# A change to a kernel

A Trainium2 kernel in raw Bass. Each change is traced through the code before it is run; then its result is given, and at the end why.

## The inputs

The reference program's inputs, by name, type and shape:

~~~text
L0_attn_x: float32 [8, 256, 128]
L0_attn_Wq: float32 [128, 128]
L0_attn_bq: float32 [128]
L0_attn_Wk: float32 [128, 128]
L0_attn_bk: float32 [128]
L0_attn_Wv: float32 [128, 128]
L0_attn_bv: float32 [128]
L0_attn_Wo: float32 [128, 128]
L0_attn_bo: float32 [128]
L0_ffn_gate_w: float32 [16, 128]
L0_ffn_w1: float32 [16, 128, 512]
L0_ffn_w2: float32 [16, 512, 128]
L1_attn_Wq: float32 [128, 128]
L1_attn_bq: float32 [128]
L1_attn_Wk: float32 [128, 128]
L1_attn_bk: float32 [128]
L1_attn_Wv: float32 [128, 128]
L1_attn_bv: float32 [128]
L1_attn_Wo: float32 [128, 128]
L1_attn_bo: float32 [128]
L1_ffn_W1: float32 [128, 512]
L1_ffn_b1: float32 [512]
L1_ffn_W2: float32 [512, 128]
L1_ffn_b2: float32 [128]
~~~

## The kernel

This version passes the check below. Parts that the changes do not touch are left out, as marked.

~~~python
from contextlib import ExitStack
import concourse.bass as bass
from concourse import mybir
F32 = mybir.dt.float32
BF16 = mybir.dt.bfloat16
U32 = mybir.dt.uint32
ALU = mybir.AluOpType
ACT = mybir.ActivationFunctionType
AX_X = mybir.AxisListType.X
P = 128
BATCH, SEQ, DM = 8, 256, 128
HEADS = 16
HD = DM // HEADS
HV = HD + 1
TILES = BATCH * SEQ // P
TOKENS = TILES * P
CH = 4
CHUNKS = TILES // CH
CT = CH * P
KT = SEQ // P
GROUPS = 4
JH = HEADS // GROUPS
ITERS = BATCH * GROUPS
VW = JH * HV
TOPU = 27
ROUNDS = 4
MASKED = 1024.0
SCALE = HD ** -0.5
EPS = 1e-5
NEG = -3.0e38
EXPERTS, HID = 16, 512
HC = HID // P
CAP = 160
CAPH = CAP // 2
SLOTS = EXPERTS * CAP
RING = 8
XB = 4
ER = TILES * EXPERTS
PARTS = 3
STACK = PARTS * PARTS * HD
def build(nc, x, w0, bqk0, bv0, bo0, gate, w1, w2, w5, bqk1, bv1, bo1, ffw1, ffb1, ffw2, ffb2,
          ident_d, neg_ident_d, hmask_d, cos_d, sin_d, triu_d, rev_d, spill_d, out):
    with ExitStack() as ctx:
        def sb(name, shape, dt=F32):
            return ctx.enter_context(nc.sbuf_tensor(name, shape, dt))
        def sem(name):
            return ctx.enter_context(nc.semaphore(name))
        def pair(name):
            return [sem(f"{name}0"), sem(f"{name}1")]
        dispatched = nc.dram_tensor("dispatched", (SLOTS + TOKENS, DM), F32, kind="Internal").ap()
        parts_d = nc.dram_tensor("parts_d", (BATCH, 2, PARTS, HD, HEADS * SEQ), BF16, kind="Internal").ap()
        expert_out = nc.dram_tensor("expert_out", (SLOTS, DM), F32, kind="Internal").ap()
# ... lines 53 to 115 left out
        ps = ctx.enter_context(nc.psum_tensor("ps", [P, 8, 512], F32))
# ... lines 117 to 172 left out
        def ps_T(m):
            return ps[:, m % 2, :]
        ps_out, ps_down = ps[:, 2, :], ps[:, 3, :]
        def ps_logits(c):
            return ps[:, 4 + c % 2, 0:CH * EXPERTS]
        ps_scores0 = ps[:, 2:4, :].rearrange("p a (b n) -> p (a b) n", b=KT)
        def ps_scores(hp):
            return ps[:, 2 * hp:2 * hp + 2, :].rearrange("p a (b n) -> p (a b) n", b=KT)
        ps_o = ps[:, 6, 0:SEQ]
        ps_ctx = ps[:, 7, 0:SEQ]
        def staggered(a, b):
            order = [(a, 0), (a, 1)] + [e for c in range(2, CHUNKS) for e in ((a, c), (b, c - 2))]
            return order + [(b, CHUNKS - 2), (b, CHUNKS - 1)]
# ... lines 186 to 189 left out
        AT = {e: m for m, e in enumerate(IN0 + OUT0 + IN1 + OUT1)}
        NORMS = {"qkv0": 0, "gates": 1, "qkv1": 2, "mlp": 3}
        @block.sync
        def _(sp):
# ... lines 194 to 213 left out
            def load_rows(i, s):
                e0 = i * RING + s * XB
                sp.dma_start(xg[:, s], dispatched[bass.ds(e0 * CAP, XB * CAP), :].rearrange("(a p) d -> p a d", p=CAPH))\
                    .then_inc(xg_in[s], 16)
            def store_rows(i, r):
                e = i * RING + r
                sp.wait_ge(y_saved, i * RING + r + 1)
                sp.dma_start(expert_out[bass.ds(e * CAP, CAP), :].rearrange("(a p) d -> p a d", p=CAPH), y_sb[:, r])\
                    .then_inc(y_out, 16)
# ... lines 223 to 231 left out
            for c in range(CHUNKS):
                sp.wait_ge(part_made, PARTS * (c + 1))
                for b in (2 * c, 2 * c + 1):
                    for a in range(PARTS):
                        for i in range(2):
                            sp.dma_start(parts_d[b, i, a].rearrange("d (h t) -> h d t", h=HEADS),
                                         parts[c % 2][:, a, i, b % 2 * SEQ:(b % 2 + 1) * SEQ]).then_inc(parts_out, 16)
                    sp.wait_ge(parts_out, 16 * 2 * PARTS * (b + 1))
                    if b >= 2:
                        sp.wait_ge(scores_done[1], 2 * GROUPS * (b - 1))
                    if b:
                        sp.wait_ge(stack_in, 16 * 4 * b)
                    rows = b % 2 * 2 * HEADS
                    for a in range(PARTS):
                        sp.dma_start(stack[a * STACK // PARTS:(a + 1) * STACK // PARTS, rows:rows + HEADS, :],
                                     parts_d[b, 0, a].unsqueeze(0).to_broadcast([PARTS, HD, HEADS * SEQ])).then_inc(stack_in, 16)
                    sp.dma_start(stack[0:STACK, rows + HEADS:rows + 2 * HEADS, :],
                                 parts_d[b, 1].rearrange("a d n -> (a d) n").unsqueeze(0).to_broadcast([PARTS, PARTS * HD, HEADS * SEQ]))\
                        .then_inc(stack_in, 16)
            with sp.Fori(0, CHUNKS) as c:
                sp.wait_ge(added, c + 1)
                sp.dma_start(out.rearrange("b (t p) d -> p (b t) d", p=P)[:, bass.ds(c * CH, CH), :],
# ... lines 254 to 256 left out
        def _(pool):
# ... lines 258 to 260 left out
            def rstd(n, c):
                pool.wait_ge(ln_step, (CH + 1) * (n * CHUNKS + c + 1))
                if n == 0 and c == 0:
                    pool.wait_ge(setup_done, 1)
                cs = slice(c * CH, (c + 1) * CH)
                nc.gpsimd.tensor_tensor(ln_rstd[:, cs], ln_ve[:, cs], neg_half[:, cs], ALU.pow).then_inc(rstd_done, 1)
            def add_bias(n, c, bias):
                pool.wait_ge(normed, CH * (n * CHUNKS + c + 1))
                xs = x_sb[:, c * CH:(c + 1) * CH, :]
                nc.gpsimd.tensor_tensor(xs, xs, bias[:].unsqueeze(1).to_broadcast([P, CH, DM]), ALU.add).then_inc(bias_added, 1)
            def spread(dst, i, it, hp):
                b, g = it // GROUPS, it % GROUPS
                src = qk_all[:, i, bass.ds(b * SEQ, SEQ)].unsqueeze(1).to_broadcast([P, 2, SEQ])
                m = hmask[:, bass.ds(g * JH + 2 * hp, 2)].unsqueeze(2).to_broadcast([P, 2, SEQ])
                return nc.gpsimd.tensor_tensor(dst[:, 2 * hp:2 * hp + 2, :], src, m, ALU.mult)
            def stage_q(it, hp):
                if it is not first:
                    pool.wait_ge(scores_done[0], 2 * it + hp - 1)
                spread(q_st, 0, it, hp).then_inc(q_staged[0], 1)
            def stack_row(it):
                return it // GROUPS % 2 * (2 * HEADS) + it % GROUPS * JH
            def stage_stacked(it, hp):
                if hp == 0:
                    pool.wait_ge(stack_in, 16 * 4 * (it // GROUPS + 1))
                if it is not first:
                    pool.wait_ge(scores_done[1], 2 * it + hp - 1)
                nc.gpsimd.tensor_copy(q_parts[:, 2 * hp:2 * hp + 2, :], stack[:, bass.ds(stack_row(it) + 2 * hp, 2), :])\
                    .then_inc(q_staged[1], 1)
            def leave(c, a):
                pool.wait_ge(part_made, PARTS * c + a + 1)
                whole = qk_all[:, :, c * CT:(c + 1) * CT] if a == 0 else left
                nc.gpsimd.tensor_tensor(left, whole, parts[c % 2][:, a], ALU.subtract).then_inc(left_made, 1)
            def stage_k(it, hp):
                if it is not first:
                    pool.wait_ge(probs_T[0], 2 * (2 * it + hp - 1))
                spread(k_st, 1, it, hp).then_inc(k_staged, 1)
            def masks(it, hp):
                n = 2 * it + hp
                pool.wait_ge(peak_done, n + 1)
                if it is not first:
                    pool.wait_ge(probs_T[0], 2 * (n - 1))
                pool.wait_ge(tops_done, 4 * n + 4)
                pool.sem_inc(mask_go, 1)
                for u in range(4):
                    nc.gpsimd.tensor_scalar(mask[:, hp, u, :], s_sb[:, hp, u, :], top[:, hp, u, TOPU - 1:TOPU], peak[:, hp, u:u + 1],
                                            ALU.is_lt, ALU.add).then_inc(masked, 1)
            def stage_v(L, it):
                b, g = it // GROUPS, it % GROUPS
                if it is not first:
                    pool.wait_ge(pv_done[L], 2 * it)
                nc.gpsimd.tensor_copy(
                    v_st[:, :, :, 0:HV],
                    v_all[:, bass.ds(b * KT, KT), bass.ds(g, 1), :].rearrange("p t a (j d) -> p t (a j) d", d=HV),
                ).then_inc(v_staged[L], 1)
            first = 0
            def serve0():
                pool.wait_ge(q_saved[0], CHUNKS)
                pool.wait_ge(k_saved[0], CHUNKS)
                pool.wait_ge(v_saved[0], TILES)
                pool.wait_ge(setup_done, 3)
                def step(it, values, following):
                    for hp in range(2):
                        if following is not None:
                            stage_q(following, hp)
                        stage_k(it, hp)
                        if values is not None and hp == 0:
                            stage_v(0, values)
                        masks(it, hp)
                stage_q(first, 0)
                stage_q(first, 1)
                step(first, None, 1)
                step(1, first, 2)
                with pool.Fori(2, ITERS - 1) as it:
                    step(it, it - 1, it + 1)
                step(ITERS - 1, ITERS - 2, None)
                stage_v(0, ITERS - 1)
            def serve1():
                pool.wait_ge(q_saved[1], CHUNKS)
                pool.wait_ge(v_saved[1], TILES)
                def step(it, values):
                    stage_stacked(it, 0)
                    stage_stacked(it, 1)
                    if values is not None:
                        stage_v(1, values)
                step(first, None)
                step(1, first)
                done = 2
                for c in range(1, CHUNKS):
                    for a in range(PARTS):
                        step(done + a, done + a - 1)
                        if a < PARTS - 1:
                            leave(c, a)
                    end = ITERS if c == CHUNKS - 1 else c * ITERS // CHUNKS
                    with pool.Fori(done + PARTS, end) as it:
                        step(it, it - 1)
                    done = end
                stage_v(1, ITERS - 1)
            for c in range(CHUNKS):
                rstd(0, c)
            pool.wait_ge(consts_in, 16 * 7)
            for c in range(CHUNKS):
                add_bias(0, c, bo_b[0])
            serve0()
            for c in range(CHUNKS):
                rstd(1, c)
            pool.wait_ge(zeroed, 16)
            pool.wait_ge(slots_ready, 2)
            for t in range(TILES):
                pool.indirect_dma_start(dispatched[:, :], bass.IndirectOffsetOnAxis(slot_idx[:, t:t + 1], 0),
                                        xn_all[:, t, :], None).then_inc(scattered, 16)
            for r in range(RING):
                pool.wait_ge(ey_done, r + 1)
                pool.dma_start(w1_ring[:, r], w1[RING + r]).then_inc(w_again[r], 16)
                pool.dma_start(w2_ring[:, r], w2[RING + r].rearrange("(c p) d -> p c d", p=P)).then_inc(w_again[r], 16)
            pool.wait_ge(y_out, 16 * EXPERTS)
            pool.wait_ge(scattered, 16 * TILES)
            for t in range(TILES):
                pool.indirect_dma_start(xn_all[:, t, :], None, expert_out[:, :],
                                        bass.IndirectOffsetOnAxis(back_idx[:, t:t + 1], 0)).then_inc(gathered[t // CH], 16)
            for c in range(CHUNKS):
                rstd(2, c)
            pool.wait_ge(late_in, 16 * 6)
            for c in range(CHUNKS):
                add_bias(2, c, bo_b[1])
                if c == 1:
                    for a in range(PARTS - 1):
                        leave(0, a)
            serve1()
            pool.wait_ge(ff_in, 16 * 4)
            for c in range(CHUNKS):
                rstd(3, c)
                if c:
                    add_bias(3, c - 1, ffb2_b)
            add_bias(3, CHUNKS - 1, ffb2_b)
        @block.scalar
        def _(act):
            def save_rowsT(use, c):
                m = AT[use, c]
                act.wait_ge(rows_T, m + 1)
                nc.scalar.activation(rowsT[:, m % 2, :], ps_T(m), ACT.Copy).then_inc(rowsT_saved, 1)
            def save_q(c):
                act.wait_ge(proj_done[0], 3 * c + 1)
                nc.scalar.activation(qk_all[:, 0, c * CT:(c + 1) * CT], ps_q, ACT.Identity, bias=bqk[0][:, 0:1]).then_inc(q_saved[0], 1)
            def save_rope_q(c):
                if c:
                    act.wait_ge(q_saved[1], c)
                for i, p in enumerate((ps_q, ps_qr)):
                    act.wait_ge(proj_done[1], 5 * c + 1 + i)
                    nc.scalar.activation(rope_t[:, i, 0, :], p, ACT.Identity, bias=bqk[1][:, 2 * i:2 * i + 1]).then_inc(rope_q, 1)
            def part(c, a):
                if a == 0:
                    act.wait_ge(q_saved[1], c + 1)
                    act.wait_ge(k_saved[1], c + 1)
                    if c >= 2:
                        act.wait_ge(parts_out, 16 * 4 * PARTS * (c - 1))
                else:
                    act.wait_ge(left_made, (PARTS - 1) * c + a)
                whole = qk_all[:, :, c * CT:(c + 1) * CT] if a == 0 else left
                nc.scalar.activation(parts[c % 2][:, a], whole, ACT.Copy).then_inc(part_made, 1)
            def save_logits(c):
                act.wait_ge(logits_done, c + 1)
                nc.scalar.activation(logits[:, c * CH:(c + 1) * CH, :], ps_logits(c).rearrange("p (t e) -> p t e", e=EXPERTS),
                                     ACT.Copy).then_inc(logits_saved, 1)
            def save_hidden(c):
                for i in range(2):
                    act.wait_ge(h_done, HC * c + i + 1)
                    nc.scalar.activation(hT[:, c % 2, i, :], ps[:, 4 + i, :], ACT.Relu, bias=ffb1_sb[:, i:i + 1]).then_inc(h_saved_a, 1)
            after = {"qkv0": save_q, "gates": save_logits, "qkv1": save_rope_q, "mlp": save_hidden}
            def walk(entries):
                save_rowsT(*entries[0])
                for e, following in zip(entries, entries[1:] + [None]):
                    if following:
                        save_rowsT(*following)
                    if e[0] in after:
                        after[e[0]](e[1])
                    if e == ("qkv1", 1):
                        for a in range(PARTS):
                            part(0, a)
            def exps(L, it, hp):
                n = 2 * it + hp
                act.wait_ge(neg_done[L], n + 1)
                if it is not first:
                    act.wait_ge(probs_T[L], 2 * (2 * it + hp - 2) + 2)
                src = ps_scores(hp)
                for u in range(4):
                    nc.scalar.activation(e_sb[:, hp, u, :], src[:, u, :], ACT.Exp,
                                         bias=negm[:, hp, u:u + 1], scale=SCALE).then_inc(exp_done[L], 1)
            def save_scores(it, hp):
                act.wait_ge(scores_done[0], 2 * it + hp + 1)
                if it is not first:
                    act.wait_ge(masked, 4 * (2 * it + hp - 1))
                nc.scalar.activation(s_sb[:, hp], ps_scores0, ACT.Copy).then_inc(scores_saved, 1)
            def top_exps(it, hp):
                n = 2 * it + hp
                for jj in range(2):
                    act.wait_ge(probs_T[0], 2 * n + jj + 1)
                    if it is not first:
                        act.wait_ge(pv_done[0], n - 1)
                    nc.scalar.activation(pt_sb[:, hp, jj].rearrange("p a n -> p (a n)"), ps[:, 4 + jj, :], ACT.Exp, scale=SCALE)\
                        .then_inc(pt_done[0], 1)
            def attention0():
                for hp in range(2):
                    save_scores(first, hp)
                save_scores(1, 0)
                top_exps(first, 0)
                save_scores(1, 1)
                top_exps(first, 1)
                with act.Fori(2, ITERS) as it:
                    save_scores(it, 0)
                    top_exps(it - 1, 0)
                    save_ot(0, it - 2)
                    save_scores(it, 1)
                    top_exps(it - 1, 1)
                top_exps(ITERS - 1, 0)
                save_ot(0, ITERS - 2)
                top_exps(ITERS - 1, 1)
                save_ot(0, ITERS - 1)
            def save_pt(it, hp):
                n = 2 * it + hp
                act.wait_ge(probs_T[1], 2 * n + 1)
                if it is not first:
                    act.wait_ge(pv_done[1], n - 1)
                nc.scalar.activation(pt_sb[:, hp, 0].rearrange("p a n -> p (a n)"), ps[:, 4, :], ACT.Copy).then_inc(pt_done[1], 1)
            def save_ot(L, it):
                act.wait_ge(pv_done[L], 2 * it + 2)
                if it is not first:
                    act.wait_ge(ctx_T[L], it)
                nc.scalar.activation(ot_sb[:], ps_o, ACT.Copy).then_inc(ot_saved[L], 1)
            first = 0
            def attention1():
                def step(it, prev):
                    exps(1, it, 0)
                    if prev is not None:
                        save_pt(prev, 1)
                    exps(1, it, 1)
                    save_pt(it, 0)
                    if prev is not None:
                        save_ot(1, prev)
                step(first, None)
                step(1, first)
                done = 2
                for c in range(1, CHUNKS):
                    for a in range(PARTS):
                        step(done + a, done + a - 1)
                        part(c, a)
                    end = ITERS if c == CHUNKS - 1 else c * ITERS // CHUNKS
                    with act.Fori(done + PARTS, end) as it:
                        step(it, it - 1)
                    done = end
                save_pt(ITERS - 1, 1)
                save_ot(1, ITERS - 1)
            act.wait_ge(consts_in, 16 * 7)
            walk(IN0)
            attention0()
            walk(OUT0)
            act.wait_ge(rstep, 2)
            nc.scalar.activation(rt[:, 1], rt[:, 0], ACT.Exp).then_inc(gate_exp, 1)
            def save_y(e):
                act.wait_ge(ey_done, e + 1)
                if e >= RING:
                    act.wait_ge(y_out, 16 * (e - RING + 1))
                nc.scalar.activation(y_sb[:, e % RING].rearrange("p a d -> p (a d)"),
                                     ps[0:CAPH, 6 + e % 2, 0:2 * DM], ACT.Copy).then_inc(y_saved, 1)
            for e in range(EXPERTS):
                act.wait_ge(xe_T, e + 1)
                if e >= 2:
                    act.wait_ge(eh_done, 2 * (e - 2) + 2)
                nc.scalar.activation(xeT[:, e % 2, :], ps[:, e % 2, 0:CAP], ACT.Copy).then_inc(xeT_done, 1)
                if e >= 2:
                    save_y(e - 2)
            save_y(EXPERTS - 2)
            save_y(EXPERTS - 1)
            act.wait_ge(late_in, 16 * 6)
            walk(IN1)
            attention1()
            act.wait_ge(ff_in, 16 * 4)
            walk(OUT1)
        @block.tensor
        def _(pe):
            first = 0
            def turn_rows(use, c):
                m = AT[use, c]
                if use in NORMS:
                    pe.wait_ge(normed, CH * (NORMS[use] * CHUNKS + c + 1))
                if m >= 2:
                    pe.wait_ge(rowsT_saved, m - 1)
                for t in range(CH):
                    mm = nc.tensor.transpose(ps_T(m)[:, t * P:(t + 1) * P], xn_all[:, c * CH + t, :], ident[:])
                mm.then_inc(rows_T, 1)
            def qkv(L, c, rT, tile):
                w = wqkvo[L]
                if c:
                    pe.wait_ge(q_saved[L], c)
                    pe.wait_ge(k_saved[L], c)
                    pe.wait_ge(v_saved[L], CH * c)
                nc.tensor.matmul(ps_q, w[:, 0, :], rT, start=True, stop=True).then_inc(proj_done[L], 1)
                if L == 1:
                    nc.tensor.matmul(ps_qr, w[:, 4, :], rT, start=True, stop=True).then_inc(proj_done[L], 1)
                nc.tensor.matmul(ps_k, w[:, 1, :], rT, start=True, stop=True).then_inc(proj_done[L], 1)
                if L == 1:
                    nc.tensor.matmul(ps_kr, w[:, 5, :], rT, start=True, stop=True).then_inc(proj_done[L], 1)
                for t in range(CH):
                    mm = nc.tensor.matmul(ps_v[:, t * P:(t + 1) * P], tile(t), w[:, 2, :], start=True, stop=True)
                mm.then_inc(proj_done[L], 1)
            def project(L, c, tile):
                if c:
                    pe.wait_ge(res_done[L], c)
                for t in range(CH):
                    mm = nc.tensor.matmul(ps_out[:, t * P:(t + 1) * P], tile(t), wqkvo[L][:, 3, :], start=True, stop=True)
                mm.then_inc(out_done[L], 1)
            def gates(c, tile):
                if c >= 2:
                    pe.wait_ge(logits_saved, c - 1)
                for t in range(CH):
                    mm = nc.tensor.matmul(ps_logits(c)[:, t * EXPERTS:(t + 1) * EXPERTS], tile(t), gate_sb[:], start=True, stop=True)
                mm.then_inc(logits_done, 1)
            def mlp(c, rT):
                for i in range(HC):
                    if c:
                        pe.wait_ge(h_saved_a if i < 2 else h_saved_v, 2 * c)
                    nc.tensor.matmul(ps[:, 4 + i, :], ffw1_sb[:, i * P:(i + 1) * P], rT, start=True, stop=True).then_inc(h_done, 1)
                if c:
                    mlp_down(c - 1)
                if c == CHUNKS - 1:
                    mlp_down(c)
            def mlp_down(c):
                pe.wait_ge(h_saved_a, 2 * c + 2)
                pe.wait_ge(h_saved_v, 2 * c + 2)
                if c:
                    pe.wait_ge(added, c)
                for t in range(CH):
                    for i in range(HC):
                        mm = nc.tensor.matmul(ps_down[:, t * P:(t + 1) * P], hT[:, c % 2, i, t * P:(t + 1) * P], ffw2_sb[:, i, :],
                                              start=(i == 0), stop=(i == HC - 1))
                mm.then_inc(ff_done, 1)
# ... lines 596 to 599 left out
                def tile(t):
                    return rT[:, t * P:(t + 1) * P]
# ... lines 602 to 609 left out
            def walk(entries):
                turn_rows(*entries[0])
                for e, following in zip(entries, entries[1:] + [None]):
                    if following:
                        turn_rows(*following)
                    product(*e)
            def scores(L, it, hp):
                pe.wait_ge(q_staged[L], 2 * it + hp + 1)
                if L == 0:
                    if not (it is first and hp == 0):
                        pe.wait_ge(scores_saved, 2 * it + hp)
                    dst = ps_scores0
                else:
                    if it is not first:
                        pe.wait_ge(exp_done[1], 4 * (2 * it + hp - 1))
                    dst = ps_scores(hp)
                b = it // GROUPS
                for jj in range(2):
                    if L == 0:
                        q, k = q_st, qk_all[:, 1, bass.ds(b * SEQ, SEQ)]
                    else:
                        q = q_parts
                        k = stack[:, bass.ds(b % 2 * (2 * HEADS) + HEADS + it % GROUPS * JH + 2 * hp + jj, 1), :].rearrange("p a n -> p (a n)")
                    for qt in range(KT):
                        mm = nc.tensor.matmul(dst[:, 2 * jj + qt, :], q[:, 2 * hp + jj, qt * P:(qt + 1) * P], k, start=True, stop=True)
                mm.then_inc(scores_done[L], 1)
            def masked_scores(it, hp):
# ... lines 637 to 639 left out
                for jj in range(2):
                    if not (it is first and hp == 0):
                        pe.wait_ge(pt_done[0], 2 * n + jj - 1)
                    pe.wait_ge(masked, 4 * n + 2 * jj + 2)
# ... lines 644 to 650 left out
                    mm.then_inc(probs_T[0], 1)
            def turn(L, it, hp):
                n = 2 * it + hp
                for jj in range(2):
                    pe.wait_ge(exp_done[L], 4 * n + 2 * jj + 2)
                    if not (it is first and hp == 0):
                        pe.wait_ge(pt_done_v if jj else pt_done[1], n)
                    for kt in range(KT):
                        for qt in range(KT):
                            mm = nc.tensor.transpose(ps[:, 4 + jj, kt * SEQ + qt * P:kt * SEQ + (qt + 1) * P],
                                                     e_sb[:, hp, 2 * jj + qt, kt * P:(kt + 1) * P], ident[:])
                    mm.then_inc(probs_T[L], 1)
            def sum_values(L, it, hp):
                n = 2 * it + hp
                if hp == 0:
                    pe.wait_ge(v_staged[L], it + 1)
                    if it is not first:
                        pe.wait_ge(ot_saved[L], it)
                if L == 0:
                    pe.wait_ge(pt_done[0], 2 * n + 2)
                else:
                    pe.wait_ge(pt_done[1], n + 1)
                    pe.wait_ge(pt_done_v, n + 1)
                for kt in range(KT):
                    for jj in range(2):
                        j = 2 * hp + jj
                        mm = nc.tensor.matmul(ps_o[32 * j:32 * j + 32, :], v_st[:, kt, j, :], pt_sb[:, hp, jj, kt, :],
                                              start=(kt == 0), stop=(kt == KT - 1), skip_group_check=True)
                mm.then_inc(pv_done[L], 1)
            def turn_back(L, it):
                pe.wait_ge(ot_saved[L], it + 1)
                if it is not first:
                    pe.wait_ge(ctx_done[L], it)
                for qt in range(KT):
                    mm = nc.tensor.transpose(ps_ctx[:, qt * P:(qt + 1) * P], ot_sb[:, qt * P:(qt + 1) * P], ident[:])
                mm.then_inc(ctx_T[L], 1)
            def attention0():
                scores(0, first, 0)
                scores(0, first, 1)
                scores(0, 1, 0)
                masked_scores(first, 0)
                scores(0, 1, 1)
                masked_scores(first, 1)
                sum_values(0, first, 0)
                with pe.Fori(2, ITERS) as it:
                    scores(0, it, 0)
                    masked_scores(it - 1, 0)
                    sum_values(0, it - 2, 1)
                    scores(0, it, 1)
                    masked_scores(it - 1, 1)
                    sum_values(0, it - 1, 0)
                    turn_back(0, it - 2)
                masked_scores(ITERS - 1, 0)
                sum_values(0, ITERS - 2, 1)
                masked_scores(ITERS - 1, 1)
                sum_values(0, ITERS - 1, 0)
                turn_back(0, ITERS - 2)
                sum_values(0, ITERS - 1, 1)
                turn_back(0, ITERS - 1)
            def attention1():
                L = 1
                scores(L, first, 0)
                scores(L, first, 1)
                turn(L, first, 0)
                scores(L, 1, 0)
                turn(L, first, 1)
                sum_values(L, first, 0)
                scores(L, 1, 1)
                turn(L, 1, 0)
                sum_values(L, first, 1)
                with pe.Fori(2, ITERS) as it:
                    scores(L, it, 0)
                    turn(L, it - 1, 1)
                    turn_back(L, it - 2)
                    sum_values(L, it - 1, 0)
                    scores(L, it, 1)
                    turn(L, it, 0)
                    sum_values(L, it - 1, 1)
                turn(L, ITERS - 1, 1)
                turn_back(L, ITERS - 2)
                sum_values(L, ITERS - 1, 0)
                sum_values(L, ITERS - 1, 1)
                turn_back(L, ITERS - 1)
            pe.wait_ge(consts_in, 16 * 7)
            walk(IN0)
            pe.wait_ge(q_saved[0], CHUNKS)
            pe.wait_ge(k_saved[0], CHUNKS)
            pe.wait_ge(v_saved[0], TILES)
            attention0()
            pe.wait_ge(route_in, 16 * 4)
            pe.wait_ge(ctx_done[0], ITERS)
            walk(OUT0)
            pe.wait_ge(mask_done, 1)
            pe.wait_ge(setup_dve, 3)
            flat = mask_b[:].rearrange("p t e -> p (t e)")
            nc.tensor.matmul(ps[:, 6, 0:ER], triu_b[:], flat, start=True, stop=False, skip_group_check=True)
            for t in range(1, TILES):
                mm = nc.tensor.matmul(ps[:, 6, t * EXPERTS:ER], ones_b[:], flat[:, 0:ER - t * EXPERTS], start=False,
                                      stop=(t == TILES - 1), skip_group_check=True)
            mm.then_inc(cum_done, 1)
            def expert_rows(e):
                s = (e // XB) % 2
                pe.wait_ge(xg_in[s], 16 * (e // RING + 1))
                if e >= 2:
                    pe.wait_ge(xeT_done, e - 1)
                for a in range(2):
                    mm = nc.tensor.transpose(ps[:, e % 2, a * CAPH:(a + 1) * CAPH], xg[:, s, 2 * (e % XB) + a, :], ident[0:CAPH, 0:CAPH])
                mm.then_inc(xe_T, 1)
            def expert_up(e):
                r = e % RING
                pe.wait_ge(w_in[r] if e < RING else w_again[r], 32)
                pe.wait_ge(xeT_done, e + 1)
                if e >= 2:
                    pe.wait_ge(relu_done, 2 * (e - 2) + 2)
                for bank in range(2):
                    for i in range(2):
                        c = 2 * bank + i
                        mm = nc.tensor.matmul(ps[:, 2 + 2 * (e % 2) + bank, i * CAP:(i + 1) * CAP],
                                              w1_ring[:, r, c * P:(c + 1) * P], xeT[:, e % 2, :], start=True, stop=True)
                    mm.then_inc(eh_done, 1)
            def expert_down(e):
                pe.wait_ge(relu_done, 2 * e + 2)
                if e >= 2:
                    pe.wait_ge(y_saved, e - 1)
                for a in range(2):
                    for c in range(HC):
                        mm = nc.tensor.matmul(ps[0:CAPH, 6 + e % 2, a * DM:(a + 1) * DM], ehT[:, e % 2, c, a * CAPH:(a + 1) * CAPH],
                                              w2_ring[:, e % RING, c, :], start=(c == 0), stop=(c == HC - 1))
                mm.then_inc(ey_done, 1)
            pe.wait_ge(logits_saved, CHUNKS)
            pe.wait_ge(slots_ready, 2)
            expert_rows(0)
            for e in range(EXPERTS):
                if e + 1 < EXPERTS:
                    expert_rows(e + 1)
                expert_up(e)
                if e:
                    expert_down(e - 1)
            expert_down(EXPERTS - 1)
            pe.wait_ge(relu_done, 2 * EXPERTS)
            pe.wait_ge(y_saved, EXPERTS)
            pe.wait_ge(late_in, 16 * 6)
# ... lines 793 to 801 left out
        def _(dve):
            first = 0
            def row_stats(n, c):
                for t in range(c * CH, (c + 1) * CH):
                    last = nc.vector.bn_stats(stats[:, t, :], x_sb[:, t, :])
                last.then_inc(stats_done, 1)
                dve.wait_ge(stats_done, n * CHUNKS + c + 1)
                for t in range(c * CH, (c + 1) * CH):
                    nc.vector.bn_aggr(ln_mv[:, t, :], stats[:, t, :]).then_inc(ln_step, 1)
                dve.wait_ge(ln_step, (CH + 1) * (n * CHUNKS + c) + CH)
                cs = slice(c * CH, (c + 1) * CH)
                nc.vector.tensor_scalar(ln_ve[:, cs], ln_mv[:, cs, 1], EPS, None, ALU.add).then_inc(ln_step, 1)
            def normalize(n, c):
                dve.wait_ge(rstd_done, n * CHUNKS + c + 1)
                for t in range(c * CH, (c + 1) * CH):
                    nc.vector.tensor_scalar(xn_all[:, t, :], x_sb[:, t, :], ln_mv[:, t, 0:1], ln_rstd[:, t:t + 1],
                                            ALU.subtract, ALU.mult).then_inc(normed, 1)
            def save_v(L, c, count):
                dve.wait_ge(proj_done[L], count)
                for t in range(CH):
                    dst = v_all[:, c * CH + t].rearrange("p g (j d) -> p g j d", d=HV)[:, :, :, 0:HD]
                    nc.vector.tensor_tensor(dst, ps_v[:, t * P:(t + 1) * P].rearrange("p (g j d) -> p g j d", g=GROUPS, j=JH),
                                            bv_b[L][:].rearrange("p (g j d) -> p g j d", g=GROUPS, j=JH), ALU.add).then_inc(v_saved[L], 1)
            def save_kv0(c):
                dve.wait_ge(proj_done[0], 3 * c + 2)
                nc.vector.tensor_scalar(qk_all[:, 1, c * CT:(c + 1) * CT], ps_k, bqk[0][:, 1:2], None, ALU.add).then_inc(k_saved[0], 1)
                save_v(0, c, 3 * c + 3)
            def save_qkv1(c):
                for i, p in enumerate((ps_k, ps_kr)):
                    dve.wait_ge(proj_done[1], 5 * c + 3 + i)
                    nc.vector.tensor_scalar(rope_t[:, i, 1, :], p, bqk[1][:, 2 * i + 1:2 * i + 2], None, ALU.add).then_inc(rope_step, 1)
                save_v(1, c, 5 * c + 5)
                dve.wait_ge(rope_q, 2 * c + 2)
                dve.wait_ge(rope_step, 6 * c + 2)
                for i, f in enumerate((cos_t, sin_t)):
                    nc.vector.tensor_tensor(rope_t[:, i], rope_t[:, i], f[:].unsqueeze(1).to_broadcast([P, 2, CT]), ALU.mult).then_inc(rope_step, 2)
                dve.wait_ge(rope_step, 6 * c + 6)
                nc.vector.tensor_tensor(qk_all[:, 1, c * CT:(c + 1) * CT], rope_t[:, 0, 1, :], rope_t[:, 1, 1, :], ALU.add).then_inc(k_saved[1], 1)
                nc.vector.tensor_tensor(qk_all[:, 0, c * CT:(c + 1) * CT], rope_t[:, 0, 0, :], rope_t[:, 1, 0, :], ALU.add).then_inc(q_saved[1], 1)
            def top_half(it, hp):
                n = 2 * it + hp
                dve.wait_ge(scores_saved, n + 1)
                if it is not first:
                    dve.wait_ge(masked, 4 * (n - 1))
                dve.sem_inc(top_step, 1)
                k = 1
                for r in range(ROUNDS):
                    src = rest if r else s_sb[:, hp]
                    last = r == ROUNDS - 1
                    for u in range(4):
                        if r:
                            dve.wait_ge(top_step, k - 3 + u * last)
                        nc.vector.max(top[:, hp, u, 8 * r:8 * r + 8], src[:, u, :]).then_inc(tops_done if last else top_step, 1)
                        k += not last
                    if r == 0:
                        dve.wait_ge(top_step, k)
                        nc.vector.tensor_scalar(peak[:, hp], top[:, hp, :, 0], 1 / MASKED, None, ALU.mult).then_inc(peak_done, 1)
                    if not last:
                        for u in range(4):
                            dve.wait_ge(top_step, k - 3)
                            nc.vector.match_replace(rest[:, u, :], top[:, hp, u, 8 * r:8 * r + 8], src[:, u, :], NEG).then_inc(top_step, 1)
                            k += 1
                dve.wait_ge(top_step, k)
                dve.sem_clear(top_step)
            def max_half(it, hp):
                s = ps_scores(hp)
                dve.wait_ge(scores_done[1], 2 * it + hp + 1)
                nc.vector.tensor_reduce(row_max[:, :, hp], s, AX_X, ALU.max).then_inc(max_done, 1)
                dve.wait_ge(max_done, 2 * it + hp + 1)
                nc.vector.tensor_scalar(negm[:, hp, :], row_max[:, :, hp], -SCALE, None, ALU.mult).then_inc(neg_done[1], 1)
            def contexts(L, it):
                b, g = it // GROUPS, it % GROUPS
                dve.wait_ge(ctx_T[L], it + 1)
                v = ps_ctx.rearrange("p (q j d) -> p q j d", q=KT, j=JH)
                nc.vector.reciprocal(recip[:], v[:, :, :, HD]).then_inc(recip_done[L], 1)
                dve.wait_ge(recip_done[L], it + 1)
                dst = xn_all[:, bass.ds(b * KT, KT), bass.ds(g * JH * HD, JH * HD)].rearrange("p q (j d) -> p q j d", d=HD)
                nc.vector.tensor_tensor(dst, v[:, :, :, 0:HD], recip[:].unsqueeze(3).to_broadcast([P, KT, JH, HD]), ALU.mult)\
                    .then_inc(ctx_done[L], 1)
            def attention0():
                for it in range(3):
                    top_half(it, 0)
                    top_half(it, 1)
                with dve.Fori(3, ITERS) as it:
                    top_half(it, 0)
                    contexts(0, it - 3)
                    top_half(it, 1)
                for it in range(ITERS - 3, ITERS):
                    contexts(0, it)
            def save_pt(it, hp):
                n = 2 * it + hp
                dve.wait_ge(probs_T[1], 2 * n + 2)
                if it is not first:
                    dve.wait_ge(pv_done[1], n - 1)
                nc.vector.tensor_copy(pt_sb[:, hp, 1].rearrange("p a n -> p (a n)"), ps[:, 5, :]).then_inc(pt_done_v, 1)
            def attention1():
                max_half(first, 0)
                max_half(first, 1)
                save_pt(first, 0)
                max_half(1, 0)
                save_pt(first, 1)
                max_half(1, 1)
                save_pt(1, 0)
                with dve.Fori(2, ITERS) as it:
                    max_half(it, 0)
                    save_pt(it - 1, 1)
                    contexts(1, it - 2)
                    max_half(it, 1)
                    save_pt(it, 0)
                save_pt(ITERS - 1, 1)
                contexts(1, ITERS - 2)
                contexts(1, ITERS - 1)
            def add_attention(L, c):
                dve.wait_ge(bias_added, (L * CHUNKS) + c + 1)
                dve.wait_ge(out_done[L], c + 1)
                xs = x_sb[:, c * CH:(c + 1) * CH, :]
                nc.vector.tensor_tensor(xs, xs, ps_out.rearrange("p (t d) -> p t d", d=DM), ALU.add).then_inc(res_done[L], 1)
                dve.wait_ge(res_done[L], c + 1)
                row_stats(2 * L + 1, c)
            nc.vector.memset(ones_b[:], 1.0).then_inc(setup_dve, 1)
            nc.vector.memset(zero_rows[:], 0.0).then_inc(setup_dve, 1)
            for c in range(CHUNKS + 2):
                if c < CHUNKS:
                    dve.wait_ge(x_in[c], 16)
                    row_stats(0, c)
                if 1 <= c <= CHUNKS:
                    normalize(0, c - 1)
                if c == 1:
                    dve.wait_ge(consts_in, 16 * 7)
                if c >= 2:
                    save_kv0(c - 2)
            attention0()
            dve.wait_ge(route_in, 16 * 4)
            nc.vector.tensor_copy(triu_b[:], triu[:]).then_inc(setup_dve, 1)
            for c in range(CHUNKS):
                add_attention(0, c)
                if c:
                    normalize(1, c - 1)
            normalize(1, CHUNKS - 1)
            steps = [0]
            def step(ins):
                ins.then_inc(rstep, 1)
                steps[0] += 1
                dve.wait_ge(rstep, steps[0])
            def col(a):
                return a.unsqueeze(2).to_broadcast([P, TILES, EXPERTS])
            lmax, who, esum, prob, place, keep, slot, tmp, weight = (rs[:, i, :] for i in range(9))
            dve.wait_ge(logits_saved, CHUNKS)
            step(nc.vector.tensor_reduce(lmax, logits[:], AX_X, ALU.max))
            step(nc.vector.tensor_tensor(rt[:, 0], logits[:], col(lmax), ALU.subtract))
            step(nc.vector.tensor_scalar(rt[:, 2], rt[:, 0], 0.0, None, ALU.is_ge))
            step(nc.vector.tensor_tensor(rt[:, 2], rt[:, 2], rev[:], ALU.mult))
            step(nc.vector.tensor_reduce(who, rt[:, 2], AX_X, ALU.max))
            step(nc.vector.tensor_tensor(rt[:, 3], rt[:, 2], col(who), ALU.is_equal))
            nc.vector.tensor_copy(mask_b[:], rt[:, 3]).then_inc(mask_done, 1)
            dve.wait_ge(gate_exp, 1)
            step(nc.vector.tensor_reduce(esum, rt[:, 1], AX_X, ALU.add))
            step(nc.vector.reciprocal(prob, esum))
            dve.wait_ge(cum_done, 1)
            step(nc.vector.tensor_tensor(rt[:, 0], rt[:, 3], ps[:, 6, 0:ER].rearrange("p (t e) -> p t e", e=EXPERTS), ALU.mult))
            step(nc.vector.tensor_reduce(place, rt[:, 0], AX_X, ALU.add))
            step(nc.vector.tensor_scalar(keep, place, float(CAP), None, ALU.is_le))
            step(nc.vector.tensor_scalar(tmp, who, -float(CAP), float(EXPERTS * CAP - 1), ALU.mult, ALU.add))
            step(nc.vector.tensor_tensor(slot, tmp, place, ALU.add))
            step(nc.vector.tensor_tensor(tmp, slot, spill[:], ALU.subtract))
            step(nc.vector.tensor_tensor(tmp, tmp, keep, ALU.mult))
            nc.vector.tensor_tensor(slot_idx[:], tmp, spill[:], ALU.add).then_inc(slots_ready, 1)
            nc.vector.tensor_tensor(back_idx[:], slot, keep, ALU.mult).then_inc(slots_ready, 1)
            step(nc.vector.tensor_tensor(weight, prob, keep, ALU.mult))
            for e in range(EXPERTS):
                for bank in range(2):
# ... lines 973 to 975 left out
                    nc.vector.tensor_scalar(ehT[:, e % 2, 2 * bank:2 * bank + 2, :].rearrange("p c n -> p (c n)"),
                                            ps[:, 2 + 2 * (e % 2) + bank, 0:2 * CAP], 0.0, None, ALU.max).then_inc(relu_done, 1)
            dve.wait_ge(ey_done, EXPERTS)
            nc.vector.memset(ring[STACK // 32 * 32:P], 0.0).then_inc(stack_zeroed, 1)
            def add_moe(c):
                dve.wait_ge(gathered[c], 16 * CH)
                for t in range(c * CH, (c + 1) * CH):
                    nc.vector.scalar_tensor_tensor(out=x_sb[:, t, :], in0=xn_all[:, t, :], scalar=weight[:, t:t + 1], in1=x_sb[:, t, :],
                                                   op0=ALU.mult, op1=ALU.add).then_inc(moe_added, 1)
                dve.wait_ge(moe_added, CH * (c + 1))
                row_stats(2, c)
# ... lines 987 to 997 left out
            def save_hidden(c):
                for i in range(2, HC):
                    dve.wait_ge(h_done, HC * c + i + 1)
                    nc.vector.tensor_scalar(hT[:, c % 2, i, :], ps[:, 4 + i, :], ffb1_sb[:, i:i + 1], 0.0, ALU.add, ALU.max).then_inc(h_saved_v, 1)
            def add_mlp(c):
                dve.wait_ge(bias_added, 2 * CHUNKS + c + 1)
                dve.wait_ge(ff_done, c + 1)
                xs = x_sb[:, c * CH:(c + 1) * CH, :]
                nc.vector.tensor_tensor(xs, xs, ps_down.rearrange("p (t d) -> p t d", d=DM), ALU.add).then_inc(added, 1)
# ... lines 1007 to 1015 left out
def kernel(**inputs):
    import numpy as np
    import concourse.bacc as bacc
    from concourse.bass_utils import run_bass_kernel_spmd
    a = {k: np.asarray(v) for k, v in inputs.items()}
    f32 = np.float32
    swap = np.arange(DM) ^ 1
    def columns(*rows):
        return np.ascontiguousarray(np.stack(rows, axis=1))
    d = np.arange(DM) % HD
    inv_freq = (f32(1.0) / f32(10000.0) ** (np.arange(0, HD, 2, dtype=f32) / f32(HD))).astype(f32)
    angle = (inv_freq[d % (HD // 2)][:, None] * np.tile(np.arange(SEQ, dtype=f32), CT // SEQ)[None, :]).astype(f32)
    sign = np.where(d % 2 == 0, f32(-1), f32(1))[:, None]
    token = np.arange(TILES, dtype=f32)[None, :] * P + np.arange(P, dtype=f32)[:, None]
    arrays = {
        "x": a["L0_attn_x"],
# ... lines 1032 to 1047 left out
        "neg_ident_d": np.eye(P, dtype=f32) * f32(-MASKED),
        "hmask_d": (np.arange(DM)[:, None] // HD == np.arange(HEADS)[None, :]).astype(f32),
        "cos_d": np.cos(angle).astype(f32),
        "sin_d": (sign * np.sin(angle)).astype(f32),
# ... lines 1052 to 1057 left out
    args = {k: nc.dram_tensor(f"in_{k}", v.shape, F32, kind="ExternalInput").ap() for k, v in arrays.items()}
    out = nc.dram_tensor("out_0", (BATCH, SEQ, DM), F32, kind="ExternalOutput").ap()
# ... lines 1060 to 1063 left out
~~~

## The check

Each version is built for the chip and then run in the instruction-level simulator with its race detector on. The run must end, and the outputs must be finite and agree with the reference within bounds. A version can fail by a data race, a semaphore race, a deadlock, NaN or inf, wrong values, a read of memory that it has not written, or a refusal by the build. The simulator fills memory that was never written with NaN and refuses most reads of bytes that still belong to an earlier tile.

## Change 1, to the kernel above

~~~diff
--- before.py
+++ after.py
@@ -348,8 +348,8 @@
                 for c in range(1, CHUNKS):
                     for a in range(PARTS):
                         step(done + a, done + a - 1)
-                        if a < PARTS - 1:
-                            leave(c, a)
+                        if a:
+                            leave(c, a - 1)
                     end = ITERS if c == CHUNKS - 1 else c * ITERS // CHUNKS
                     with pool.Fori(done + PARTS, end) as it:
                         step(it, it - 1)
@@ -488,25 +488,26 @@
                 nc.scalar.activation(ot_sb[:], ps_o, ACT.Copy).then_inc(ot_saved[L], 1)
             first = 0
             def attention1():
-                def step(it, prev):
+                def step(it, prev, before_prev):
+                    if before_prev is not None:
+                        save_ot(1, before_prev)
                     exps(1, it, 0)
                     if prev is not None:
                         save_pt(prev, 1)
                     exps(1, it, 1)
                     save_pt(it, 0)
-                    if prev is not None:
-                        save_ot(1, prev)
-                step(first, None)
-                step(1, first)
+                step(first, None, None)
+                step(1, first, None)
                 done = 2
                 for c in range(1, CHUNKS):
                     for a in range(PARTS):
-                        step(done + a, done + a - 1)
+                        step(done + a, done + a - 1, done + a - 2)
                         part(c, a)
                     end = ITERS if c == CHUNKS - 1 else c * ITERS // CHUNKS
                     with act.Fori(done + PARTS, end) as it:
-                        step(it, it - 1)
+                        step(it, it - 1, it - 2)
                     done = end
+                save_ot(1, ITERS - 2)
                 save_pt(ITERS - 1, 1)
                 save_ot(1, ITERS - 1)
             act.wait_ge(consts_in, 16 * 7)
@@ -708,29 +709,34 @@
                 sum_values(0, ITERS - 1, 1)
                 turn_back(0, ITERS - 1)
             def attention1():
-                L = 1
-                scores(L, first, 0)
-                scores(L, first, 1)
-                turn(L, first, 0)
-                scores(L, 1, 0)
-                turn(L, first, 1)
-                sum_values(L, first, 0)
-                scores(L, 1, 1)
-                turn(L, 1, 0)
-                sum_values(L, first, 1)
-                with pe.Fori(2, ITERS) as it:
-                    scores(L, it, 0)
-                    turn(L, it - 1, 1)
-                    turn_back(L, it - 2)
-                    sum_values(L, it - 1, 0)
-                    scores(L, it, 1)
-                    turn(L, it, 0)
-                    sum_values(L, it - 1, 1)
-                turn(L, ITERS - 1, 1)
-                turn_back(L, ITERS - 2)
-                sum_values(L, ITERS - 1, 0)
-                sum_values(L, ITERS - 1, 1)
-                turn_back(L, ITERS - 1)
+                second, last = 1, ITERS - 1
+                def first_step(it):
+                    scores(1, it, 1)
+                    turn(1, it - 1, 1)
+                    if it is not second:
+                        turn_back(1, it - 2)
+                    sum_values(1, it - 1, 0)
+                def second_step(it):
+                    if it is not last:
+                        scores(1, it + 1, 0)
+                    if it is not first:
+                        sum_values(1, it - 1, 1)
+                    turn(1, it, 0)
+                scores(1, first, 0)
+                scores(1, first, 1)
+                second_step(first)
+                first_step(second)
+                second_step(second)
+                with pe.Fori(2, ITERS - 1) as it:
+                    first_step(it)
+                    second_step(it)
+                first_step(last)
+                second_step(last)
+                turn(1, ITERS - 1, 1)
+                turn_back(1, ITERS - 2)
+                sum_values(1, ITERS - 1, 0)
+                sum_values(1, ITERS - 1, 1)
+                turn_back(1, ITERS - 1)
             pe.wait_ge(consts_in, 16 * 7)
             walk(IN0)
             pe.wait_ge(q_saved[0], CHUNKS)
@@ -897,17 +903,17 @@
             def attention1():
                 max_half(first, 0)
                 max_half(first, 1)
+                max_half(1, 0)
                 save_pt(first, 0)
-                max_half(1, 0)
+                max_half(1, 1)
                 save_pt(first, 1)
-                max_half(1, 1)
-                save_pt(1, 0)
                 with dve.Fori(2, ITERS) as it:
                     max_half(it, 0)
+                    save_pt(it - 1, 0)
+                    max_half(it, 1)
                     save_pt(it - 1, 1)
                     contexts(1, it - 2)
-                    max_half(it, 1)
-                    save_pt(it, 0)
+                save_pt(ITERS - 1, 0)
                 save_pt(ITERS - 1, 1)
                 contexts(1, ITERS - 2)
                 contexts(1, ITERS - 1)
~~~

### Trace

1. The diff, in order.
   - Pool `serve1`: `leave(c, a)` after `step(done + a)` for a = 0, 1 becomes `leave(c, a - 1)` for a = 1, 2 (`left`, `parts`, `left_made`, `part_made`).
   - ACT `attention1`: `save_ot` moves to the head of the next step with index `it - 2`, and `save_ot(1, ITERS - 2)` joins the tail (bank 6, `ot_sb`, `ot_saved`).
   - PE `attention1`: score, turn and value products are reordered (banks 0 to 7).
   - DVE `attention1`: `max_half` runs earlier and `save_pt(it, 0)` moves one trip later.

2. Notation: n = 2·it + hp. S, M, E, T, PT and V are scores, max_half, exps, turn, save_pt and sum_values; OT, TB and C are save_ot, turn_back and contexts.
   - PE: S0 S1 | S2 T0 | S3 T1 V0 | S4 V1 T2 | then for k = 2..30: S(2k+1) T(2k-1) TB(k-2) V(2k-2) S(2k+2) V(2k-1) T(2k).
   - PE end: S63 T61 TB29 V60 V61 T62 T63 TB30 V62 V63 TB31.
   - ACT: E0 E1 PT0 | E2 PT1 E3 PT2 | for k = 2..31: OT(k-2) E(2k) PT(2k-1) E(2k+1) PT(2k) | OT30 PT63 OT31.
   - DVE: M0 M1 M2 PT0 M3 PT1 | for k = 2..31: M(2k) PT(2k-2) M(2k+1) PT(2k-1) C(k-2) | PT62 PT63 C30 C31.
   Every family still runs once per n, in ascending order, so each count keeps its meaning.

3. Does the start hang? S2 waits `exp_done` ≥ 4·(2-1) = 4, which is E0, and E0 needs only M0. M2 sits before DVE's PT0 and needs S2, which PE issues before T0. T1 needs both halves of PT0, available after E1 and M2. V0 needs `v_staged[1]` ≥ 1; Pool's step 1 stages pairs 2 and 3 on `scores_done[1]` ≥ 1 and 2, then copies v. S4 needs E2 (M2 and T0). V1 needs PT1: ACT's follows E2, DVE's follows M3. T2 needs `pt_done[1]` ≥ 2 and `pt_done_v` ≥ 2, both PT1. The start drains.

4. Middle trip k, with trip k-1 complete on PE.
   - S(2k+1) needs E(2k-1), from ACT step k-1.
   - T(2k-1) needs PT(2k-2) on both engines. ACT's needs T(2k-2); DVE's follows M(2k), which needs S(2k), issued in the prior trip.
   - TB(k-2) needs OT(k-2), which needs `pv_done` ≥ 2k-2, V(2k-3), and `ctx_T` ≥ k-2. Both are prior-trip work. `ctx_done` ≥ k-2 is C(k-3).
   - V(2k-2) needs that same OT and `v_staged` ≥ k. Pool's `stage_v` waits V(2k-3).
   - S(2k+2) needs E(2k), which needs M(2k) and T(2k-2).
   - V(2k-1) needs PT(2k-1), which needs T(2k-1), M(2k+1) and V(2k-3).
   - T(2k) needs E(2k) and PT(2k-1).
   No wait points forward.

5. Can `leave` hold Pool too long? S(2k+2) needs Pool's step k+1. At k = done + a, Pool first runs `leave(c, a - 1)`, waiting `part_made` ≥ 3c + a. ACT makes that part at the end of its step k-1, after PT(2k-2), whose T(2k-2) is already past.
   For c = 1: `leave(1,0)` follows Pool step 3 and waits 4. `part(1,0)` follows ACT step 2, whose PT4 needs T4. T4 follows S6, and S6's query is staged in step 3, before the leave. `part(1,1)` then waits `left_made` ≥ 3, supplied by that leave. `leave(1,1)` follows step 4 and waits 5; `part(1,2)` waits 4. Its PT8 needs T8 after S10, whose query comes in Pool's step 5, after `leave(1,1)`; that leave needs only `part(1,1)`, so no circle closes.

6. Batch boundary: S16 (it = 8) is now issued in trip 7, before V13 and T14. It needs `stack_in` ≥ 192. Chunk 1 parts were made by ACT step 4, and SP waits only `scores_done[1]` ≥ 8. For batch 4, S32 falls in trip 15; chunk 2 parts come at steps 8 to 10 and SP waits 24. For batch 6, chunk 3 parts come at steps 16 to 18, S48 falls in trip 23, and SP waits 40. `part(3,0)` waits `parts_out` ≥ 384, chunks 0 and 1, already sendable. Nothing circles here either.

7. Tail: ACT's OT30 needs V61 and TB29, both ahead of T62. V62 needs `ot_saved` ≥ 31 (OT30) and `v_staged` ≥ 32, whose copy waits `pv_done` ≥ 62. T63 needs PT62. TB30 needs OT30. V63 needs PT63, after OT30 on ACT. OT31 waits `pv_done` ≥ 64 and `ctx_T` ≥ 31. All are reachable.

8. Do earlier scores overwrite anything? S(n) writes banks 2hp and 2hp+1 and waits 4·(n-1), so E(n-2) has finished reading, and M(n-2) precedes it through `neg_done`. M(n) rewriting `row_max` and `negm` follows S(n), hence E(n-2). `e_sb`: E(n) waits T(n-2). The PSUM page of the Trainium skill makes two engines on one bank and quadrant an error, so banks matter: T(n) waits both readers of banks 4 and 5 at n.

9. `pt_sb`: PT(n) waits `pv_done` ≥ n-1, V(n-2); V(n) waits both copies. Bank 6 is now held longer: V(2k-2) waits `ot_saved` ≥ k-1, exactly the OT of the preceding pair. V(2k-1) writes only its own heads' rows, after V(2k-2) on PE. `ot_sb`: OT(k) waits `ctx_T` ≥ k. Bank 7: TB(k) waits `ctx_done` ≥ k, which also orders `recip`. `v_st`: its copy waits V(2k-3). `q_parts` waits the score two back.

10. `left`: `leave(c,0)` waits 3c+1, after `part(c-1,2)` read it; `leave(c,1)` waits 3c+2, after `part(c,1)` read it. `stack` rows are refilled only after all scores of batch b-2, and scores remain in n order.

11. Legality: `it + 1` in a Fori body feeds only waits and `bass.ds`, the form Pool uses in `step(it, it - 1, it + 1)`; with bound 31 the largest value is 31. The `is` tests compare small ints or the very name passed; `second_step(last)` skips S64. Operands and engines are unchanged. Semaphores keep single issuers with monotone counts, and no clear is added.

12. masked_scores and product are partly left out, but the diff does not touch them. OUT1 starts after TB31, hence after OT31 and every ACT read of scores.

13. Forecast: a pass. The riskiest new access is S(2k+2) writing banks 0 and 1 before V(2k-1) and T(2k); `pe.wait_ge(exp_done[1], 4 * (2 * it + hp - 1))` closes it. The riskiest wait, the moved `leave`, is met by ACT's preceding step. What remains is unseen buffer aliasing.

Verdict before the run: it passes the check (chance of passing: 91 in 100).

### Result

The version passed the check.

## Why change 1 passed

A near version deadlocked:

~~~text
DeadlockException: Deadlock detected!
simulate(): machine quiescent with 8 timeline(s) still parked — deadlock:
  Core 0: PL waits for ACT, ACT waits for PE, PE waits for PL.
  The program has branches, so an instruction said to be still to come may never run.
  Core 0: PL is stuck at I-657 (TensorTensor, kernel.py:292): part_made (Sem208) is 3 and must be >= 4. ACT I-1250 (Activation, kernel.py:419) would add 1, but comes 3 instructions after I-1246, where ACT is stuck; 8 more instructions would add to it.
[cut]
~~~

From that version to this one:

~~~diff
--- before.py
+++ after.py
@@ -349,6 +349,6 @@
                     for a in range(PARTS):
                         step(done + a, done + a - 1)
-                        if a < PARTS - 1:
-                            leave(c, a)
+                        if a:
+                            leave(c, a - 1)
                     end = ITERS if c == CHUNKS - 1 else c * ITERS // CHUNKS
                     with pool.Fori(done + PARTS, end) as it:
~~~

The place most exposed to a break is Pool's `leave` in `serve1`, because `attention1` on PE now issues `scores(1, it + 1, 0)` before `turn(1, it, 0)`.

In the near version, `if a < PARTS - 1: leave(c, a)` put `leave(1, 0)` right after Pool's step 2. It waits `part_made` ≥ 3·1 + 0 + 1 = 4. The message shows PL stuck there, with `part_made` at 3. The fourth increment is ACT's `part(1, 0)`, after ACT's step 2, which ends in `save_pt(2, 0)` and needs `turn(1, 2, 0)`. PE reaches that turn only after `scores(1, 3, 0)`, which waits `q_staged[1]` ≥ 7, and Pool increments that only in step 3, behind the blocked `leave`. This matches "PL waits for ACT, ACT waits for PE, PE waits for PL". The printed part of the message does not say what ACT's I-1246 computes and does not show PE's instruction; likely they are that `save_pt` and those scores.

Here `if a: leave(c, a - 1)` runs `leave(1, 0)` after step 3, when `q_staged[1]` is already 8. `leave(1, 1)` waits 5 after step 4 has staged it = 4, so the turn behind `part(1, 1)` is reachable.

The deciding rule comes from the code: an engine waits in its own program order, so Pool must stage the next step's queries before waiting for a part behind them.

The trace in hindsight. The forecast was right. Step 5 decided it: it put the staging of S6 before the wait for 4, and the staging of S10 behind a wait that needs only `part(1,1)`. The near version's message shows the circle that this order avoids. Step 12 rests on left-out lines where it says "OUT1 starts after TB31", since PE's closing lines are not printed. The pass settles step 13's doubt about "unseen buffer aliasing" for the simulator only; a chip run is not run.

To carry over. When one engine's order is changed to issue the next step's scores before the current step's turn, check each wait that a helper engine makes between two staging steps: its producer must not depend on the staging that comes after it.
